# A change to a kernel

A Trainium2 kernel in raw Bass for eight cores. Each change is traced through the code before it is run; then its result is given, and at the end why.

## The inputs

From the reference program:

~~~python
kernel_name = 'mk_recurrent_d2_jaxref_r8_a1a90c'
~~~

The reference program's inputs, by name, type and shape, before any split over the cores:

~~~text
L0_attn_x: float32 [4, 1024, 128]
L0_attn_g1: float32 [128]
L0_attn_b1: float32 [128]
L0_attn_Wqkv_a: float32 [128, 384]
L0_attn_bqkv_a: float32 [384]
L0_attn_Wp_a: float32 [128, 128]
L0_attn_bp_a: float32 [128]
L0_attn_Wqkv_s: float32 [128, 384]
L0_attn_bqkv_s: float32 [384]
L0_attn_Wo_s: float32 [128, 128]
L0_attn_bo_s: float32 [128]
L0_attn_Wo: float32 [128, 128]
L0_attn_bo: float32 [128]
L0_attn_gm: float32 [128]
L0_attn_bm: float32 [128]
L0_attn_W1: float32 [128, 512]
L0_attn_b1m: float32 [512]
L0_attn_W2: float32 [512, 128]
L0_attn_b2m: float32 [128]
L0_ffn_W_fc: float32 [512, 128]
L0_ffn_ln_w: float32 [512]
L0_ffn_ln_b: float32 [512]
L0_ffn_W_proj: float32 [128, 512]
L1_attn_wq: float32 [1024, 128]
L1_attn_wk: float32 [1024, 128]
L1_attn_wv: float32 [1024, 128]
L1_attn_wo: float32 [128, 1024]
L1_ffn_w_gate: float32 [352, 128]
L1_ffn_w_up: float32 [352, 128]
L1_ffn_w_down: float32 [128, 352]
~~~

## The kernel

This version passes the check below. Parts that the changes do not touch are left out, as marked.

~~~python
from contextlib import ExitStack
import numpy as np
import concourse.bass as bass
from concourse import mybir
F32 = mybir.dt.float32
F32R = mybir.dt.float32r
BF16 = mybir.dt.bfloat16
I32 = mybir.dt.int32
ALU = mybir.AluOpType
ACT = mybir.ActivationFunctionType
X = mybir.AxisListType.X
NB, L, C = 1, 1024, 128
NCORES, NSEQ = 8, 4
P = 128
T = L // P
H0, E0 = 16, 8
GH = 4
HH = 2 * GH
H1, E1 = 16, 64
FF, FB = 512, 4
FI = 352
QB = 16
WIN_SCALE = float(np.float32(1) / np.sqrt(np.float32(E0)))
L1_SCALE = float(E1) ** -0.5
NEG = -1e30
LN_EPS = 1e-5
C_ID, C_KLE, C_JGT, C_BLK, C_CAUS, C_SELA, C_SELB, C_HM, C_HMS, C_H4, C_PICK = (
    0, 128, 256, 384, 512, 768, 896, 1024, 1032, 1040, 1044)
C_N = 1046
W_QKVA, W_QKVS, W_PA, W_OS, W_O, W_1, W_2, W_FC, W_PROJ = 0, 384, 768, 896, 1024, 1152, 1664, 2176, 2688
W_N = 3200
V_G1, V_B1, V_BQA, V_BKA, V_BQS, V_BKS, V_BPA, V_BOS, V_GM, V_BM, V_B1M, V_LNW, V_LNB = (
    0, 1, 2, 3, 4, 5, 6, 7, 8, 9, 10, 14, 18)
V_N = 22
R_BV, R_BO, R_B2 = 0, 256, 384
R_N = 512
JOBS = (
# ... lines 38 to 46 left out
JOB = {name: k for k, (name, _, _) in enumerate(JOBS)}
def drained_count(k):
    return sum(1 for _, e, _ in JOBS[:k + 1] if e == JOBS[k][1])
def before_on_pair(k):
    return max((i for i in range(k) if JOBS[i][2] == JOBS[k][2]), default=None)
class Signal:
    def __init__(self, sem, per_seq, before=0):
        self.sem, self.per_seq, self.before = sem, per_seq, before
    def __call__(self, b, count):
        return self.sem, b * self.per_seq + (self.before + count)
TQ = T // 2
SLOTS = (3, 2, 1, 0)
WIDTH = [2 * P * (j + 1) for j in range(TQ)]
P_AT = [sum(WIDTH[:j]) for j in range(TQ)]
GROUPS = (((4, 2), (5, 2)), ((6, 3), (2, 1)), ((7, 3), (3, 1)), ((0, 0),), ((1, 0),))
NG = len(GROUPS)
NPT = 3
VH = 4
X_AT = {1: "w0", 2: "w1", 3: "w2", 4: "xqT", 5: "gu0", 6: "gu1", 7: "gu2", 8: "gu3", 13: "hqT0", 14: "hqT1", 15: "hqT2"}
X_JOBS = list(X_AT.values()) + ["down"]
HALF = TQ // 2 * FI
WN = 2 * 3 * P + FI
FP4_STEPS = 18
def program(nc, x, head_w, wv_t, wo_t, wtab, vtab, rtab, ctab, w_gate, w_up, w_down, out):
    with ExitStack() as ctx:
        def sb(name, shape, dt=F32):
            return ctx.enter_context(nc.sbuf_tensor(name, shape, dt))
        def sem(name):
            return ctx.enter_context(nc.semaphore(name))
        def sig(name, per_seq, before=0):
            return Signal(sem(name), per_seq, before)
# ... lines 78 to 81 left out
        hmask = cst[:, C_HM:C_HM + HH]
        hmask_s = cst[:, C_HMS:C_HMS + HH]
        gmask = cst[:, C_H4:C_H4 + GH]
        ident_b = sb("ident_b", [P, P], BF16)
        causal_b = sb("causal_b", [P, 2 * P], BF16)
        sel = [cst[:, C_SELA:C_SELA + P], cst[:, C_SELB:C_SELB + P]]
        neg = sb("neg", [P, P])
        mhalf = sb("mhalf", [P, T])
        bqa_m = sb("bqa_m", [P, HH])
        bqs_s = sb("bqs_s", [P, 1])
        bqs_neg = sb("bqs_neg", [P, 1])
# ... lines 93 to 103 left out
        st = sb("st", [P, 8, T])
        hst = sb("hst", [P, 5, T])
        xnT = sb("xnT", [P, L])
        xaT = sb("xaT", [P, L])
        sumT = sb("sumT", [P, L])
        x1 = sb("x1", [P, T, C])
        s0 = sb("s0", [P, T, C])
        gate = sb("gate", [P, T, C])
        xc = sumT[:, :].rearrange("p (t c) -> p t c", t=T)
        wnat = xn[:, 0:2 * 3, :].rearrange("p (k t) c -> p k t c", k=2)
        wdn_rest = sb("wdn_rest", [P, FI - 2 * P])
        wstage = ((xn[:, :, :].rearrange("p t c -> p (t c)"), slice(0, T * C)), (wdn_rest[:, :], slice(T * C, WN)))
        probs = sb("probs", [P, 12 * 512])
        quarter = [probs[:, k * 512:(k + 1) * 512].rearrange("p (j r) -> p j r", j=GH) for k in range(12)]
        pr, am, ext = quarter[0:3] + quarter[11:12], quarter[7:10], quarter[10]
        ptc, ptp = quarter[3:5] + quarter[7:8], quarter[5:7] + quarter[8:9]
        h_sq = quarter[0:7] + quarter[11:12]
        nmx = sb("nmx", [P, 4, GH])
        den = sb("den", [P, 4, GH])
        rdn = sb("rdn", [P, 4, GH])
        red = sb("red", [P, P])
        poke = sb("poke", [P, 4])
        red2 = sb("red2", [P, P])
        hw = sb("hw", [P, H1 // 2, 2, C])
        wv = sb("wv", [P, H1 * E1])
        wo = sb("wo", [P, H1, C])
        nm1 = sb("nm1", [P, 2, TQ])
        dn1 = sb("dn1", [P, 2, TQ])
        rd1 = sb("rd1", [P, 2, TQ])
        qsc = sb("qsc", [P, 2, 4 * (WN // QB)])
        sg = sb("sg", [P, 2, FI])
        qfm = [w[:, :, :] for w in (x1, s0, gate)]
        with ExitStack() as layer0:
            def sb0(name, shape, dt=F32):
                return layer0.enter_context(nc.sbuf_tensor(name, shape, dt))
            wts = sb0("wts", [P, W_N])
            wfc = wts[:, W_FC:W_FC + FF]
            wproj = wts[:, W_PROJ:W_PROJ + FF].rearrange("p (f n) -> p f n", f=FB)
            big = sb0("big", [P, 8 * L])
            big0, big1 = big[:, 0:4 * L], big[:, 4 * L:8 * L]
            qam = big[:, :].rearrange("p (n j r) -> p n j r", n=T, j=HH)
            h1T = big0[:, :].rearrange("p (f r) -> p f r", f=FB)
            hid = big0[:, :].rearrange("p (t n) -> p t n", t=T)
            hidT = big1[:, :].rearrange("p (f r) -> p f r", f=FB)
            work = sb0("work", [P, 10 * L])
            kaT, qf, kf, z0, z1, z2, z3, interT, ktok_, state_ = (work[:, k * L:(k + 1) * L] for k in range(10))
            ktok, state = (w.rearrange("p (t c) -> p t c", t=T) for w in (ktok_, state_))
            val = sb0("val", [P, T, 2 * C])
            rdenT = kaT
            winT = sb0("winT", [P, L])
            linT = sb0("linT", [P, L])
            vdiff = interT.rearrange("p (t c) -> p t c", t=T)
        if True:
            def sb1(name, shape, dt=F32):
                return ctx.enter_context(nc.sbuf_tensor(name, shape, dt))
# ... lines 159 to 162 left out
            G = sb1("G", [P, H1, C])
# ... lines 164 to 173 left out
        xdq = xa[:, 0:TQ, :]
        x1q = s0[:, 0:TQ, :]
        pair = [ctx.enter_context(nc.psum_tensor(f"pair{i}", [P, 2, 512], F32)) for i in range(4)]
        def flat(k):
            return pair[k][:, :, :].rearrange("p a n -> p (a n)")
        def tiles(k):
            return flat(k).rearrange("p (t n) -> p t n", n=P)
        def jflat(name):
            return flat(JOBS[JOB[name]][2])
        def jtiles(name):
            return tiles(JOBS[JOB[name]][2])
        def bank(n):
            return pair[n // 2][:, n % 2, :]
# ... lines 187 to 218 left out
        qfm_ready = sig("qfm_ready", T)
        win_pv = sig("win_pv", 32)
        win_out = sig("win_out", T)
        lin_a = sig("lin_a", 32)
        lin_am = sig("lin_am", 32)
        lin_pv = sig("lin_pv", 32)
        lin_out = sig("lin_out", T)
        fc_full = sig("fc_filled", T)
        fc_gelu = sig("fc_gelu", T)
# ... lines 228 to 269 left out
        def drained(eng, b, name):
            k = JOB[name]
            eng.wait_ge(*(by_v if JOBS[k][1] == "v" else by_a)(b, drained_count(k)))
        def scores_of(j):
            return (bank(1), bank(0), flat(1), flat(0))[j][:, 0:WIDTH[j]]
        def t_bank(p, g):
            return bank(4 + (p * (NG + 1) + g) % 2)
        def v_bank(m):
            at = bank(4 + m % 2) if m < 4 else bank(2)
            return at.rearrange("p (t h e) -> p t h e", t=2, h=VH)
        def v_tiles(m):
            return vhl[m // 4 % 2][:, 2 * (m % 4):2 * (m % 4) + 2, :, :]
# ... lines 282 to 300 left out
        def _(pool):
# ... lines 302 to 305 left out
            def rstd(b, k, dst, src):
                pool.wait_ge(*stat_in(b, k + 1))
                pool.tensor_tensor(dst, src, mhalf[:, :], ALU.pow).then_inc(rstd_out.sem, 1)
            def first_norms(b):
                rstd(b, 0, st[:, 3, :], st[:, 2, :])
                rstd(b, 1, st[:, 5, :], st[:, 4, :])
# ... lines 312 to 320 left out
            for b in range(NB):
                steps = [0]
                def step(ins):
                    steps[0] += 1
                    ins.then_inc(p_own.sem, 1)
                def link(ins):
                    step(ins)
                    pool.wait_ge(*p_own(b, steps[0]))
                drained(pool, b, "v1")
                pool.tensor_tensor(vdiff[:, 1:T, :], val[:, 1:T, 0:C], val[:, 0:T - 1, 0:C], ALU.subtract)\
                    .then_inc(vdiff_ready.sem, 1)
                pool.tensor_tensor(xa[:, :, :], xn[:, :, :], row[:, R_BO:R_BO + C].unsqueeze(1)
                                   .broadcast_to([P, T, C]), ALU.add).then_inc(xb_ready.sem, 1)
                def mask_queries(n):
                    if n == 0:
                        pool.wait_ge(*feat(b, 2))
                    if n >= 3:
                        pool.wait_ge(*lin_a(b, 4 * (n - 2)))
                    pool.tensor_tensor(qfm[n % 3], qf[:, n * P:(n + 1) * P].unsqueeze(1).broadcast_to([P, HH, P]),
                                       hmask.unsqueeze(2).broadcast_to([P, HH, P]), ALU.mult)\
                        .then_inc(qfm_ready.sem, 1)
                for s in range(4 * T):
                    if s in (12, 18, 24):
                        mask_queries((s - 12) // 6)
                    pool.wait_ge(*win_rden(b, s + 1))
                    p = pr[s % 4]
                    pool.tensor_tensor(p[:, :, :], p[:, :, :],
                                       rdn[:, s % 4, :].unsqueeze(2).broadcast_to([P, GH, P]),
                                       ALU.mult).then_inc(win_norm.sem, 1)
                for n in range(3, T):
                    mask_queries(n)
                rstd(b, 2, hst[:, 4, :], hst[:, 3, :])
                pick = [cst[:, C_PICK + k:C_PICK + k + 1] for k in range(2)]
                fown = [0]
                def flink(ins):
                    fown[0] += 1
                    ins.then_inc(f_own, 1)
                    pool.wait_ge(f_own, fown[0])
                def own_blocks(dst, src):
                    flink(pool.tensor_scalar(tmp[:, 0:TQ, :], src[:, 0::2, :], pick[0], None, ALU.mult))
                    flink(pool.tensor_scalar(tmp[:, TQ:T, :], src[:, 1::2, :], pick[1], None, ALU.mult))
                    return pool.tensor_tensor(dst, tmp[:, 0:TQ, :], tmp[:, TQ:T, :], ALU.add)
                fp4_chain = (5.0, "double", 3.5, "add", 2.5, "add", "double", "sum",
                             0.75, "step", 1.25, "step", 1.75, "step")
                def fp4_step(part, n):
# ... lines 366 to 368 left out
                    b3 = lambda ap: ap.rearrange("p (n q) -> p n q", q=QB)
                    scale = lambda k: qsc[:, k, part * nb:part * nb + size // QB].unsqueeze(2)\
                        .broadcast_to([P, size // QB, QB])
                    if n == 0:
                        pool.wait_ge(fp4_abs, 2 * (part + 1))
# ... lines 374 to 395 left out
                for n in range(FP4_STEPS):
# ... lines 397 to 406 left out
                    fp4_step(0, n)
                own_blocks(x1q, x1).then_inc(x1q_ready, 1)
                for part in range(1, 4):
                    for n in range(FP4_STEPS):
                        fp4_step(part, n)
        @block.scalar
        def _(act):
# ... lines 414 to 425 left out
            for b in range(NB):
                def full(name):
                    act.wait_ge(*filled(b, JOB[name] + 1))
                full("xaT")
                act.activation(xaT[:, :], jflat("xaT"), ACT.Identity, bias=vec[:, V_B1:V_B1 + 1],
                               scale=vec[:, V_G1:V_G1 + 1]).then_inc(by_a.sem, 1)
                def features(job, neg_part, pos_part, bias, minus_bias, scale):
                    full(job)
                    act.activation(neg_part[:, :], jflat(job), ACT.Relu, bias=minus_bias, scale=-scale)\
                       .then_inc(feat_neg.sem, 1)
                    act.activation(pos_part[:, :], jflat(job), ACT.Relu, bias=bias, scale=scale).then_inc(by_a.sem, 1)
                    act.wait_ge(*feat_neg(b, 1 if job == "ks" else 2))
                    act.activation(neg_part[:, :], neg_part[:, :], ACT.Exp, scale=-1.0).then_inc(feat_exp.sem, 1)
                features("ks", z2, z3, vec[:, V_BKS:V_BKS + 1], bks_neg[:, 0:1], 1.0)
                full("qa")
                for j in range(HH):
                    ins = act.activation(qam[:, 0:T // 2, j, :], jtiles("qa")[:, 0:T // 2, :], ACT.Identity,
                                         bias=bqa_m[:, j:j + 1], scale=hmask_s[:, j:j + 1])
                ins.then_inc(by_a.sem, 1)
                features("qs", z0, z1, bqs_s[:, 0:1], bqs_neg[:, 0:1], WIN_SCALE)
                full("ktok")
                act.activation(ktok[:, :, :], jtiles("ktok"), ACT.Copy).then_inc(by_a.sem, 1)
                def copy_transposed(s):
                    act.wait_ge(*win_tr(b, s + 1))
                    if s >= 3:
                        act.wait_ge(*win_pv(b, s - 2))
                    act.activation(ptp[s % 3][:, :, :].rearrange("p j r -> p (j r)"), bank(4 + s % 2), ACT.Copy)\
                       .then_inc(win_pc.sem, 1)
                for s in range(4 * T):
# ... lines 455 to 459 left out
                    S = pair[s % 2][:, :, :].rearrange("p a n -> p (a n)").rearrange("p (j k) -> p j k", j=GH)
                    for j in range(GH):
                        ins = act.activation(pr[s % 4][:, j, :], S[:, j, P:2 * P], ACT.Exp,
                                             bias=nmx[:, s % 4, j:j + 1], accum_out=den[:, s % 4, j:j + 1])
                    ins.then_inc(win_exp.sem, 1)
                for s in range(4 * T - 3, 4 * T):
                    copy_transposed(s)
                full("inter")
                act.activation(interT[:, P:L], jflat("inter")[:, P:L], ACT.Copy).then_inc(by_a.sem, 1)
                for t in range(T):
                    act.wait_ge(*fc_full(b, t + 1))
                    act.activation(hid[:, t, :], bank(4 + t % 2), ACT.Gelu, accum_out=hst[:, 0, t:t + 1])\
                       .then_inc(fc_gelu.sem, 1)
                act.wait_ge(*hid_mean(b, 1))
                for t in range(T):
                    ins = act.activation(h_sq[t].rearrange("p j r -> p (j r)"), hid[:, t, :], ACT.Square, bias=hst[:, 1, t:t + 1],
                                         accum_out=hst[:, 2, t:t + 1])
                ins.then_inc(hid_sq.sem, 1)
                def drain_fT(f):
                    full(f"fT_{f}")
                    act.activation(hidT[:, f, :], jflat(f"fT_{f}"), ACT.Identity,
                                   bias=vec[:, V_LNB + f:V_LNB + f + 1],
                                   scale=vec[:, V_LNW + f:V_LNW + f + 1]).then_inc(by_a.sem, 1)
                full("sumT")
                act.activation(sumT[:, :], jflat("sumT"), ACT.Identity, bias=bsum[:, 0:1]).then_inc(by_a.sem, 1)
                act.wait_ge(wstage_in, 16 * 6)
                for dst, func in ((fa, ACT.Abs), (fs, ACT.Sign)):
# ... lines 487 to 491 left out
                full("ffn")
                act.activation(gate[:, :, :], jtiles("ffn"), ACT.Silu).then_inc(by_a.sem, 1)
                full("hT")
                act.activation(xaT[:, :], jflat("hT"), ACT.Identity, bias=vec[:, V_BM:V_BM + 1],
                               scale=vec[:, V_GM:V_GM + 1]).then_inc(by_a.sem, 1)
                for f in range(FB):
                    full(f"w1_{f}")
                    act.activation(h1T[:, f, :], jflat(f"w1_{f}"), ACT.Gelu,
                                   bias=vec[:, V_B1M + f:V_B1M + f + 1]).then_inc(by_a.sem, 1)
                for n, at in enumerate((2, 3, 6, 7)):
                    act.wait_ge(g_full, n + 1)
                    act.activation(G[:, 4 * n:4 * n + 4, :].rearrange("p h c -> p (h c)"), bank(at), ACT.Copy)\
                       .then_inc(g_ready, 1)
                drained(act, b, "x1T")
                act.activation(x_hi, xnT[:, :], ACT.Copy).then_inc(x_hi_ready, 1)
                act.wait_ge(xq_full, 1)
                act.activation(xqT[:, :], bank(6), ACT.Copy).then_inc(xq_ready, 1)
                def y_hi_part(i):
                    act.wait_ge(y_full, i + 1)
                    act.activation(y_hi, bank(3), ACT.Copy, scale=L1_SCALE).then_inc(y_hi_ready, 1)
                def exp(i, n):
                    j = SLOTS[n]
                    act.wait_ge(s_max, i * TQ + n + 1)
                    act.activation(pb[i % 2][:, P_AT[j]:P_AT[j] + WIDTH[j]], scores_of(j), ACT.Exp,
                                   bias=nm1[:, i % 2, j:j + 1], accum_out=dn1[:, i % 2, j:j + 1]).then_inc(s_exp, 1)
                def pt_hi_part(p, g):
                    n = p * NG + g
                    act.wait_ge(t_full, n + 1)
                    if n >= NPT:
                        act.wait_ge(pv_done, n - NPT + 1)
                    act.activation(pt_hi[n % NPT][:, P:5 * P], t_bank(p, g), ACT.Copy).then_inc(t_hi, 1)
                def v_hi_part(m):
                    act.wait_ge(v_full, m + 1)
                    if m // 4 >= 2:
                        act.wait_ge(pv_done, (m // 4 - 1) * VH * NG)
                    act.activation(v_tiles(m)[:, :, :, 0:E1], v_bank(m), ACT.Copy).then_inc(v_hi, 1)
                def rdenT_part(p):
                    act.wait_ge(r_full, p + 1)
                    if p:
                        act.wait_ge(o_ready, p)
                    act.activation(rdT[:, :], t_bank(p, NG), ACT.Copy).then_inc(rT_ready, 1)
# ... lines 533 to 557 left out
                def fp4_parts(part):
                    act.wait_ge(fp4_done, part)
                    if part == 1:
                        src, size = xnq.rearrange("p t n -> p (t n)"), TQ * C
                        act.wait_ge(xnq_ready, 1)
                    else:
                        src, size = hh[:, (part - 2) * 2:(part - 1) * 2, :].rearrange("p t n -> p (t n)"), HALF
                        act.wait_ge(x_by_v, 2 * (part - 1))
                    act.activation(fa[:, 0:size], src, ACT.Abs).then_inc(fp4_abs, 1)
                    act.activation(fs[:, 0:size], src, ACT.Sign).then_inc(fp4_abs, 1)
# ... lines 568 to 598 left out
        def _(dve):
            own = [0]
            def bc(ap, n):
                return ap.unsqueeze(2).broadcast_to([P, ap.shape[1], n])
            def bcm(ap, n):
                return ap.unsqueeze(1).broadcast_to([P, n, ap.shape[1]])
            def slink(ins):
                own[0] += 1
                ins.then_inc(v_own, 1)
                dve.wait_ge(v_own, own[0])
# ... lines 609 to 621 left out
            def center(link, b, k, src):
                for step in range(5):
                    center_step(link, src, step)
                dve.wait_ge(*rstd_out(b, k + 1))
            def fp4_scales(link, part, *srcs):
                at = part * (WN // QB)
                first = at
                for src in srcs:
                    n = src.shape[1] * src.shape[2] // QB
                    link(dve.tensor_reduce(qsc[:, 0, at:at + n], src.rearrange("p t (n q) -> p (t n) q", q=QB), X,
                                           ALU.max, apply_absolute_value=True))
                    at += n
                sc, rs = qsc[:, 0, first:at], qsc[:, 1, first:at]
                link(dve.tensor_scalar(sc, sc, 1.0 / 6.0, 1e-12, ALU.mult, ALU.max))
                link(dve.reciprocal(rs, sc))
                dve.tensor_scalar(sc, sc, 0.5, None, ALU.mult).then_inc(fp4_scale, 1)
            def scale_xn(link, b):
                dve.wait_ge(*rstd_out(b, 1))
                dve.tensor_tensor(xn[:, :, :], xc[:, :, :], bc(st[:, 3, :], C), ALU.mult).then_inc(xn_ready.sem, 1)
                link(dve.tensor_tensor(st[:, 1, :], st[:, 3, :], st[:, 3, :], ALU.mult))
                link(dve.scalar_tensor_tensor(st[:, 7, :], st[:, 6, :], 1.0 / C, st[:, 1, :], ALU.mult, ALU.mult))
                dve.tensor_scalar(st[:, 4, :], st[:, 7, :], LN_EPS, None, ALU.add).then_inc(stat_in.sem, 1)
            def scale_xa(b):
                dve.wait_ge(*rstd_out(b, 2))
                dve.wait_ge(*xn_ready(b, 1))
                dve.tensor_tensor(xa[:, :, :], xn[:, :, :], bc(st[:, 5, :], C), ALU.mult).then_inc(xn_ready.sem, 1)
# ... lines 648 to 665 left out
            for b in range(NB):
                own[0] = 0
                def link(ins):
                    own[0] += 1
                    ins.then_inc(v_own, 1)
                    dve.wait_ge(v_own, setup_steps + own[0])
                def full(name):
                    dve.wait_ge(*filled(b, JOB[name] + 1))
# ... lines 674 to 681 left out
                for k, (pos_part, ee, ff) in enumerate(((z3, z2, kf), (z1, z0, qf))):
                    if k:
                        full("xnT")
                        dve.tensor_copy(xnT[:, :], jflat("xnT")).then_inc(by_v.sem, 1)
                    dve.wait_ge(*feat_exp(b, k + 1))
                    dve.scalar_tensor_tensor(ff[:, :], ee[:, :], 0.0001, pos_part[:, :], ALU.add, ALU.add)\
# ... lines 688 to 693 left out
                def beside_window(s):
                    if s == 4:
                        full("kv")
                        dve.tensor_tensor(tmp[:, 0:T - 1, :], jtiles("kv")[:, 0:T - 1, :],
                                          bcm(cst[:, C_BLK:C_BLK + P], T - 1), ALU.mult).then_inc(by_v.sem, 1)
                    if s == 5:
                        drained(dve, b, "kv")
                        link(dve.tensor_copy(state[:, 1, :], tmp[:, 0, :]))
                    n = s - 4
                    if 2 <= n < T:
                        if n > 2:
                            dve.wait_ge(*state_step(b, n - 2))
                        dve.tensor_tensor(state[:, n, :], state[:, n - 1, :], tmp[:, n - 1, :], ALU.add)\
                           .then_inc(state_step.sem, 1)
                    if s == T + 4:
                        dve.wait_ge(*feat(b, 2))
                        link(dve.tensor_tensor_scan(z0[:, :], kf[:, :], kf[:, :], 0.0, ALU.add, ALU.bypass))
                    if s == T + 5:
                        dve.tensor_tensor(z2[:, :], z0[:, :], qf[:, :], ALU.mult).then_inc(feat.sem, 1)
                def scores_there(s):
                    dve.wait_ge(*win_scores(b, s + 1))
                def win_front(s):
                    n = s // 4
                    S = pair[s % 2][:, :, :].rearrange("p a n -> p (a n)").rearrange("p (j k) -> p j k", j=GH)
                    if s < 4:
                        scores_there(s)
                        own[0] += 1
                        dve.memset(poke[:, s:s + 1], 0.0).then_inc(v_own, 1)
                    before = S[:, :, 0:P] if n else bcm(neg[:, :], GH)
                    link(dve.copy_predicated(S[:, :, P:2 * P], bcm(cst[:, C_JGT:C_JGT + P].bitcast(I32), GH), before))
                    dve.tensor_reduce(nmx[:, s % 4, :], S[:, :, P:2 * P], X, ALU.max, negate=True)\
                       .then_inc(win_max.sem, 1)
                def win_recip(s):
                    dve.wait_ge(*win_exp(b, s + 1))
                    dve.reciprocal(rdn[:, s % 4, :], den[:, s % 4, :]).then_inc(win_rden.sem, 1)
                def win_mask(s):
                    dve.wait_ge(*win_pc(b, s + 1))
                    if s >= 3:
                        dve.wait_ge(*win_pv(b, s - 2))
                    if s + 4 < 4 * T:
                        scores_there(s + 4)
                    dve.tensor_tensor(ptc[s % 3][:, :, :], ptp[s % 3][:, :, :], bcm(cst[:, C_KLE:C_KLE + P], GH),
                                      ALU.mult).then_inc(win_pt.sem, 1)
                def pick(n):
                    link(dve.tensor_tensor(ext[:, :, :], bank(6 + n % 2).rearrange("p (j r) -> p j r", j=GH),
                                           bc(gmask, P), ALU.mult))
                    return ext[:, :, :].rearrange("p j r -> p r j")
                def win_extract(n):
                    dve.wait_ge(*win_pv(b, 4 * n + 4))
                    dve.tensor_reduce(winT[:, n * P:(n + 1) * P], pick(n), X, ALU.add).then_inc(win_out.sem, 1)
                for s in range(4 * T + 6):
                    if 4 <= s < 4 * T + 4:
                        win_mask(s - 4)
                    if s < 4 * T:
                        win_front(s)
                    if 1 <= s <= 4 * T:
                        win_recip(s - 1)
                    if s >= 9 and s % 4 == 1:
                        win_extract(s // 4 - 2)
                    beside_window(s)
                def lin_evac(s):
                    dve.wait_ge(*lin_a(b, s + 1))
                    if s >= 3:
                        dve.wait_ge(*lin_pv(b, s - 2))
                    dve.tensor_tensor(am[s % 3][:, :, :], bank(s % 4).rearrange("p (j r) -> p j r", j=GH),
                                      bcm(cst[:, C_KLE:C_KLE + P], GH), ALU.mult).then_inc(lin_am.sem, 1)
                def lin_extract(n):
                    at = slice(n * P, (n + 1) * P)
                    dve.wait_ge(*lin_pv(b, 4 * n + 4))
                    link(dve.tensor_reduce(red[:, :], pick(n), X, ALU.add))
                    src = red
                    if n:
                        link(dve.tensor_tensor(red2[:, :], red[:, :], interT[:, at], ALU.add))
                        src = red2
                    dve.tensor_tensor(linT[:, at], src[:, :], rdenT[:, at], ALU.mult).then_inc(lin_out.sem, 1)
                full("den")
                dve.tensor_scalar(z1[:, :], jflat("den"), 1e-6, None, ALU.add).then_inc(by_v.sem, 1)
                for s in range(4 * T + 3):
                    if s < 4 * T:
                        lin_evac(s)
                    if s == 9:
                        drained(dve, b, "inter")
                    if s % 4 == 1 and s // 4 < T:
                        at = slice(s // 4 * P, (s // 4 + 1) * P)
                        if s == 1:
                            drained(dve, b, "den")
                        own[0] += 1
                        dve.reciprocal(rdenT[:, at], z1[:, at]).then_inc(v_own, 1)
                    if s >= 6 and s % 4 == 2 and s // 4 - 1 < T:
                        lin_extract(s // 4 - 1)
                    if s == 10:
                        dve.wait_ge(*fc_gelu(b, T))
                        dve.tensor_scalar(hst[:, 1, :], hst[:, 0, :], -1.0 / FF, None, ALU.mult)\
                           .then_inc(hid_mean.sem, 1)
                    if s == 14:
                        dve.wait_ge(wstage_in, 16 * 6)
                        fp4_scales(link, 0, xn[:, :, :], wdn_rest[:, :].unsqueeze(1))
                    if s == 24:
                        dve.wait_ge(*hid_sq(b, 1))
                        dve.tensor_scalar(hst[:, 3, :], hst[:, 2, :], 1.0 / FF, LN_EPS, ALU.mult, ALU.add)\
                           .then_inc(stat_in.sem, 1)
                    if s == 27:
                        dve.wait_ge(*rstd_out(b, 3))
                    if 27 <= s < 27 + T:
                        t = s - 27
                        dve.tensor_scalar(hid[:, t, :], hid[:, t, :], hst[:, 1, t:t + 1], hst[:, 4, t:t + 1],
                                          ALU.add, ALU.mult).then_inc(hid_norm.sem, 1)
                full("mixed")
                dve.wait_ge(*xb_ready(b, 1))
                dve.tensor_tensor(s0[:, :, :], jtiles("mixed"), xa[:, :, :], ALU.add).then_inc(by_v.sem, 1)
                drained(dve, b, "mixed")
                center(link, b, 3, s0[:, :, :])
                dve.tensor_tensor(xa[:, :, :], xc[:, :, :], bc(st[:, 3, :], C), ALU.mult).then_inc(xn_ready.sem, 1)
                link(dve.tensor_tensor(s0[:, :, :], s0[:, :, :], bcm(row[:, R_B2:R_B2 + C], T), ALU.add))
                drained(dve, b, "ffn")
                link(dve.tensor_tensor(tmp[:, :, :], s0[:, :, :], gate[:, :, :], ALU.mult))
                link(dve.tensor_tensor(s0[:, :, :], tmp[:, :, :], xs[:, :, :], ALU.add))
                full("mlp")
                dve.tensor_tensor(tmp[:, :, :], jtiles("mlp"), gate[:, :, :], ALU.mult).then_inc(by_v.sem, 1)
                drained(dve, b, "mlp")
                link(dve.tensor_tensor(x1[:, :, :], tmp[:, :, :], s0[:, :, :], ALU.add))
                center(link, b, 4, x1[:, :, :])
                dve.tensor_tensor(xn[:, :, :], xc[:, :, :], bc(st[:, 3, :], C), ALU.mult).then_inc(xn_ready.sem, 1)
                dve.wait_ge(*xn_ready(b, 4))
                full("x1T")
                dve.tensor_copy(xnT[:, :], jflat("x1T")).then_inc(by_v.sem, 1)
                drained(dve, b, "x1T")
                dve.wait_ge(x_hi_ready, 1)
                dve.tensor_tensor(x_lo, xnT[:, :], x_hi, ALU.subtract).then_inc(x_lo_ready, 1)
                def y_lo_part(i):
                    dve.wait_ge(y_hi_ready, i + 1)
                    dve.scalar_tensor_tensor(y_lo, bank(3), L1_SCALE, y_hi, ALU.mult, ALU.subtract)\
                       .then_inc(y_lo_ready, 1)
                def row_max(i, n):
                    j = SLOTS[n]
                    dve.wait_ge(s_full, i * TQ + n + 1)
                    dve.tensor_reduce(nm1[:, i % 2, j:j + 1], scores_of(j), X, ALU.max, negate=True).then_inc(s_max, 1)
                def row_rden(i):
                    dve.wait_ge(s_exp, (i + 1) * TQ)
                    dve.reciprocal(rd1[:, i % 2, :], dn1[:, i % 2, :]).then_inc(r_ready, 1)
                def out_part(p):
                    dve.wait_ge(rT_ready, p + 1)
                    dve.wait_ge(pv_done, (p + 1) * NG)
                    if p >= 2:
                        dve.wait_ge(o_done, p - 1)
                    dve.tensor_tensor(oT[p % 2][:, :], bank(6), rdT[:, :], ALU.mult).then_inc(o_ready, 1)
                def pt_lo_part(p, g):
                    n = p * NG + g
                    dve.wait_ge(t_hi, n + 1)
                    dve.tensor_tensor(pt_lo[n % NPT][:, P:5 * P], t_bank(p, g), pt_hi[n % NPT][:, P:5 * P],
                                      ALU.subtract).then_inc(t_lo, 1)
                def v_lo_part(m):
                    dve.wait_ge(v_hi, m + 1)
                    v = v_tiles(m)
                    dve.tensor_tensor(v[:, :, :, E1:2 * E1], v_bank(m), v[:, :, :, 0:E1], ALU.subtract)\
                       .then_inc(v_lo, 1)
                def ffn_part(i):
                    if i == 0:
                        dve.wait_ge(xnq_ready, 1)
                        fp4_scales(link, 1, xnq)
                    if i == 7:
                        fp4_scales(link, 2, hh[:, 0:2, :])
                    if i == 10:
                        fp4_scales(link, 3, hh[:, 2:4, :])
                    if i in X_AT and X_AT[i].startswith("gu"):
                        t = int(X_AT[i][2])
                        dve.wait_ge(x_by_a, X_JOBS.index(X_AT[i]) + 1)
                        dve.tensor_tensor(hh[:, t, :], bank(5)[:, 0:FI], sg[:, t % 2, :], ALU.mult).then_inc(x_by_v, 1)
# ... lines 862 to 892 left out
        def _(pe):
            def mm(o, lhsT, rhs, start=True, stop=True, **kw):
                return pe.matmul(o, lhsT, rhs, start=start, stop=stop, **kw)
            pe.wait_ge(loaded, 16 * 4)
            pe.wait_ge(pool_const, 3)
            pe.wait_ge(abs_sums, 2)
            mm(bank(7)[:, 0:2], ones[:, :], rsum[:, :]).then_inc(set_pe, 1)
            for b in range(NB):
                def begin(name):
                    k = before_on_pair(JOB[name])
                    if k is not None:
                        drained(pe, b, JOBS[k][0])
                def end(ins):
                    ins.then_inc(filled.sem, 1)
                def transpose_tiles(name, src):
                    begin(name)
                    for t in range(T):
                        ins = pe.transpose(jtiles(name)[:, t, :], src[:, t, :], ident)
                    end(ins)
                def wide(name, lhsT, rhs):
                    begin(name)
                    for a in range(2):
                        ins = mm(jflat(name)[:, a * 512:(a + 1) * 512], lhsT, rhs[:, a * 512:(a + 1) * 512])
                    end(ins)
# ... lines 917 to 924 left out
                transpose_tiles("xnT", xn)
# ... lines 926 to 947 left out
                for s in range(4 * T + 5):
# ... lines 949 to 952 left out
                    if s < 4 * T:
# ... lines 954 to 957 left out
                        S = pair[s % 2][:, :, :].rearrange("p a n -> p (a n)").rearrange("p (j k) -> p j k", j=GH)
# ... lines 959 to 964 left out
                    if 0 <= t < 4 * T:
                        pe.wait_ge(*win_norm(b, t + 1))
                        if t >= 2:
                            pe.wait_ge(*win_pc(b, t - 1))
                        for j in range(GH):
                            ins = pe.transpose(bank(4 + t % 2)[:, j * P:(j + 1) * P], pr[t % 4][:, j, :], ident)
                        ins.then_inc(win_tr.sem, 1)
                    u = s - 5
                    if 0 <= u < 4 * T:
                        n, g = u // 4, u % 4
                        pe.wait_ge(*win_pt(b, u + 1))
                        if u == 4:
                            pe.wait_ge(*vdiff_ready(b, 1))
                        if g == 0 and n >= 2:
                            pe.wait_ge(*win_out(b, n - 1))
                        o = bank(6 + n % 2)[32 * g:32 * g + 32, :]
                        ch = slice(32 * g, 32 * g + 32)
                        own_part = ptc[u % 3][:, :, :].rearrange("p j r -> p (j r)")
                        whole = ptp[u % 3][:, :, :].rearrange("p j r -> p (j r)")
                        if n:
                            mm(o, vdiff[:, n, ch], own_part, stop=False)
                            ins = mm(o, val[:, n - 1, ch], whole, start=False)
                        else:
                            ins = mm(o, val[:, n, ch], own_part)
                        ins.then_inc(win_pv.sem, 1)
                pe.wait_ge(*feat(b, 3))
                pe.wait_ge(*win_exp(b, 4 * T))
                wide("den", cst[:, C_BLK:C_BLK + P], z2)
                pe.wait_ge(*win_out(b, T))
                begin("inter")
                pe.wait_ge(*state_step(b, T - 2))
                for n in range(1, T):
                    ins = mm(jtiles("inter")[:, n, :], state[:, n, :], qf[:, n * P:(n + 1) * P])
                end(ins)
                for s in range(4 * T + 2):
                    if s < 4 * T:
                        n, g = s // 4, s % 4
                        rows, j0 = slice(64 * (g // 2), 64 * (g // 2) + 64), GH * (g % 2)
                        if s >= 4:
                            pe.wait_ge(*lin_am(b, s - 3))
                        if g == 0:
                            pe.wait_ge(*qfm_ready(b, n + 1))
                        mm(bank(s % 4), kf[rows, n * P:(n + 1) * P],
                           qfm[n % 3][rows, j0:j0 + GH, :].rearrange("p j r -> p (j r)"))\
                            .then_inc(lin_a.sem, 1)
                    if s < T:
                        if s >= 2:
                            pe.wait_ge(*fc_gelu(b, s - 1))
                        elif s == 0:
                            pe.wait_ge(tern_ready, 2)
                            drained(pe, b, "den")
                            drained(pe, b, "xnT")
                        mm(bank(4 + s % 2), xnT[:, s * P:(s + 1) * P], wfc).then_inc(fc_full.sem, 1)
                    u = s - 2
                    if 0 <= u:
                        n, g = u // 4, u % 4
                        pe.wait_ge(*lin_am(b, u + 1))
                        if g == 0 and n >= 2:
                            pe.wait_ge(*lin_out(b, n - 1))
                        elif u == 0:
                            drained(pe, b, "inter")
                        mm(bank(6 + n % 2)[32 * g:32 * g + 32, :], val[:, n, C + 32 * g:C + 32 * g + 32],
                           am[u % 3][:, :, :].rearrange("p j r -> p (j r)")).then_inc(lin_pv.sem, 1)
                pe.wait_ge(*lin_out(b, T))
                begin("sumT")
                for a in range(2):
                    at = slice(a * 512, (a + 1) * 512)
                    o = jflat("sumT")[:, at]
                    mm(o, wts[:, W_PA:W_PA + C], winT[:, at], stop=False)
                    ins = mm(o, wts[:, W_OS:W_OS + C], linT[:, at], start=False)
                end(ins)
                def transpose_hidden(f):
                    begin(f"fT_{f}")
                    for t in range(T):
                        ins = pe.transpose(jtiles(f"fT_{f}")[:, t, :], hid[:, t, f * P:(f + 1) * P], ident)
                    end(ins)
                pe.wait_ge(*hid_norm(b, T))
# ... lines 1042 to 1044 left out
                for t in range(T):
                    ins = mm(jtiles("mixed")[:, t, :], sumT[:, t * P:(t + 1) * P], wts[:, W_O:W_O + C])
                end(ins)
                for f in range(1, FB):
# ... lines 1049 to 1051 left out
                for t in range(T):
                    for f in range(FB):
                        ins = mm(jtiles("ffn")[:, t, :], hidT[:, f, t * P:(t + 1) * P], wproj[:, f, :],
                                 start=(f == 0), stop=(f == FB - 1))
                end(ins)
# ... lines 1057 to 1078 left out
                def proj_y(i):
                    if i:
                        pe.wait_ge(s_exp, (i - 1) * TQ + 2)
                    mm(bank(3), G[:, i, :], xqT[:, :]).then_inc(y_full, 1)
                def scores(i, n):
                    j = SLOTS[n]
# ... lines 1085 to 1088 left out
                    if n == 1 and i:
                        pe.wait_ge(v_lo, min(4 + i, 16))
                    if n >= 2:
                        pe.wait_ge(s_exp, i * TQ + 1)
                    w = WIDTH[j]
                    S = scores_of(j)
# ... lines 1095 to 1102 left out
                def project_v(m):
                    if m >= 4:
                        pe.wait_ge(s_exp, (m - 4) * TQ + 2)
                    elif m >= 2:
                        pe.wait_ge(v_lo, m - 1)
                    for a in range(2):
                        t = 2 * (m % 4) + a
                        ins = mm(v_bank(m)[:, a, :, :].rearrange("p h e -> p (h e)"), xnT[:, t * P:(t + 1) * P],
                                 wv[:, m // 4 * VH * E1:(m // 4 + 1) * VH * E1])
                    ins.then_inc(v_full, 1)
                def transposes(p, g):
                    n = p * NG + g
                    pe.wait_ge(s_exp, p * TQ + (TQ - min(j for _, j in GROUPS[g])))
                    if g < 2:
                        if g == 1 and p:
# ... lines 1118 to 1128 left out
                def transpose_rden(p):
                    pe.wait_ge(r_ready, p + 1)
                    pe.wait_ge(t_lo, (p + 1) * NG - 1)
                    for j in range(TQ):
                        ins = pe.transpose(t_bank(p, NG)[:, j * P:(j + 1) * P],
                                           rd1[:, p % 2, j:j + 1].broadcast_to([P, P]), ident)
                    ins.then_inc(r_full, 1)
# ... lines 1136 to 1154 left out
                def project_out(p):
                    pe.wait_ge(o_ready, p + 1)
                    for t in range(TQ):
                        ins = mm(bank(7)[:, t * C:(t + 1) * C], oT[p % 2][:, t * P:(t + 1) * P], wo[:, p, :],
                                 start=(p == 0 and t == 0), skip_group_check=True)
                    ins.then_inc(o_done, 1)
                def ffn_drained(i):
                    if i in X_AT:
                        pe.wait_ge(x_by_a, X_JOBS.index(X_AT[i]) + 1)
                        if X_AT[i].startswith("gu"):
                            pe.wait_ge(x_by_v, int(X_AT[i][2]) + 1)
# ... lines 1166 to 1247 left out
def kernel(**inputs):
# ... lines 1249 to 1266 left out
    def ctab(half):
        first, second = one * (half == 0), one * (half == 1)
        tri, full = (f > p) * np.float32(NEG), np.full((P, P), np.float32(NEG))
        return np.concatenate([
            (p == f) * one, (p <= f) * one, (f > p) * one, (p // E0 == f // E0) * one,
            tri if half == 0 else tri * 0, full if half == 0 else tri,
            (p == f) * first, (p == f) * second,
            (p % 64 // E0 == f[:, 0:HH]) * one, (p % 64 // E0 == f[:, 0:HH]) * np.float32(WIN_SCALE),
            (p % 32 // E0 == f[:, 0:GH]) * one, np.full((P, 1), first), np.full((P, 1), second)],
            axis=1).astype(np.float32)
# ... lines 1277 to 1283 left out
    args = [nc.dram_tensor(k, v.shape, mybir.dt.from_np(v.dtype), kind="ExternalInput").ap()
            for k, v in maps[0].items()]
    args.append(nc.dram_tensor("out", (TQ * P, C), F32, kind="ExternalOutput").ap())
# ... lines 1287 to 1291 left out
~~~

## The check

Each version is built for the chip and then run in the instruction-level simulator with its race detector on. The run must end, and the outputs must be finite and agree with the reference within bounds. A version can fail by a data race, a semaphore race, a deadlock, NaN or inf, wrong values, a read of memory that it has not written, or a refusal by the build. The simulator fills memory that was never written with NaN and refuses most reads of bytes that still belong to an earlier tile.

## Change 1, to the kernel above

~~~diff
--- before.py
+++ after.py
@@ -115,9 +115,10 @@
         wstage = ((xn[:, :, :].rearrange("p t c -> p (t c)"), slice(0, T * C)), (wdn_rest[:, :], slice(T * C, WN)))
         probs = sb("probs", [P, 12 * 512])
         quarter = [probs[:, k * 512:(k + 1) * 512].rearrange("p (j r) -> p j r", j=GH) for k in range(12)]
-        pr, am, ext = quarter[0:3] + quarter[11:12], quarter[7:10], quarter[10]
+        pr, ext = quarter[0:3] + quarter[11:12], quarter[10]
+        am = quarter[0:8]
         ptc, ptp = quarter[3:5] + quarter[7:8], quarter[5:7] + quarter[8:9]
-        h_sq = quarter[0:7] + quarter[11:12]
+        h_sq = quarter[8]
         nmx = sb("nmx", [P, 4, GH])
         den = sb("den", [P, 4, GH])
         rdn = sb("rdn", [P, 4, GH])
@@ -132,7 +133,7 @@
         rd1 = sb("rd1", [P, 2, TQ])
         qsc = sb("qsc", [P, 2, 4 * (WN // QB)])
         sg = sb("sg", [P, 2, FI])
-        qfm = [w[:, :, :] for w in (x1, s0, gate)]
+        qfm = [w[:, 0:GH, :] for w in (x1, s0, gate)]
         with ExitStack() as layer0:
             def sb0(name, shape, dt=F32):
                 return layer0.enter_context(nc.sbuf_tensor(name, shape, dt))
@@ -336,8 +337,8 @@
                         pool.wait_ge(*feat(b, 2))
                     if n >= 3:
                         pool.wait_ge(*lin_a(b, 4 * (n - 2)))
-                    pool.tensor_tensor(qfm[n % 3], qf[:, n * P:(n + 1) * P].unsqueeze(1).broadcast_to([P, HH, P]),
-                                       hmask.unsqueeze(2).broadcast_to([P, HH, P]), ALU.mult)\
+                    pool.tensor_tensor(qfm[n % 3], qf[:, n * P:(n + 1) * P].unsqueeze(1).broadcast_to([P, GH, P]),
+                                       gmask.unsqueeze(2).broadcast_to([P, GH, P]), ALU.mult)\
                         .then_inc(qfm_ready.sem, 1)
                 for s in range(4 * T):
                     if s in (12, 18, 24):
@@ -472,7 +473,7 @@
                        .then_inc(fc_gelu.sem, 1)
                 act.wait_ge(*hid_mean(b, 1))
                 for t in range(T):
-                    ins = act.activation(h_sq[t].rearrange("p j r -> p (j r)"), hid[:, t, :], ACT.Square, bias=hst[:, 1, t:t + 1],
+                    ins = act.activation(h_sq.rearrange("p j r -> p (j r)"), hid[:, t, :], ACT.Square, bias=hst[:, 1, t:t + 1],
                                          accum_out=hst[:, 2, t:t + 1])
                 ins.then_inc(hid_sq.sem, 1)
                 def drain_fT(f):
@@ -753,9 +754,9 @@
                     beside_window(s)
                 def lin_evac(s):
                     dve.wait_ge(*lin_a(b, s + 1))
-                    if s >= 3:
-                        dve.wait_ge(*lin_pv(b, s - 2))
-                    dve.tensor_tensor(am[s % 3][:, :, :], bank(s % 4).rearrange("p (j r) -> p j r", j=GH),
+                    if s >= 8:
+                        dve.wait_ge(*lin_pv(b, 4 * (s // 4) - 4))
+                    dve.tensor_tensor(am[s % 8][:, :, :], bank(s % 4).rearrange("p (j r) -> p j r", j=GH),
                                       bcm(cst[:, C_KLE:C_KLE + P], GH), ALU.mult).then_inc(lin_am.sem, 1)
                 def lin_extract(n):
                     at = slice(n * P, (n + 1) * P)
@@ -996,35 +997,33 @@
                 for n in range(1, T):
                     ins = mm(jtiles("inter")[:, n, :], state[:, n, :], qf[:, n * P:(n + 1) * P])
                 end(ins)
-                for s in range(4 * T + 2):
-                    if s < 4 * T:
-                        n, g = s // 4, s % 4
-                        rows, j0 = slice(64 * (g // 2), 64 * (g // 2) + 64), GH * (g % 2)
-                        if s >= 4:
-                            pe.wait_ge(*lin_am(b, s - 3))
-                        if g == 0:
-                            pe.wait_ge(*qfm_ready(b, n + 1))
-                        mm(bank(s % 4), kf[rows, n * P:(n + 1) * P],
-                           qfm[n % 3][rows, j0:j0 + GH, :].rearrange("p j r -> p (j r)"))\
-                            .then_inc(lin_a.sem, 1)
-                    if s < T:
-                        if s >= 2:
-                            pe.wait_ge(*fc_gelu(b, s - 1))
-                        elif s == 0:
+                for n in range(T + 1):
+                    if n < T:
+                        pe.wait_ge(*qfm_ready(b, n + 1))
+                        if n:
+                            pe.wait_ge(*lin_am(b, 4 * n))
+                        for g in range(4):
+                            rows = slice(32 * g, 32 * g + 32)
+                            mm(bank(g), kf[rows, n * P:(n + 1) * P],
+                               qfm[n % 3][rows, :, :].rearrange("p j r -> p (j r)")).then_inc(lin_a.sem, 1)
+                        if n >= 2:
+                            pe.wait_ge(*fc_gelu(b, n - 1))
+                        elif n == 0:
                             pe.wait_ge(tern_ready, 2)
                             drained(pe, b, "den")
                             drained(pe, b, "xnT")
-                        mm(bank(4 + s % 2), xnT[:, s * P:(s + 1) * P], wfc).then_inc(fc_full.sem, 1)
-                    u = s - 2
-                    if 0 <= u:
-                        n, g = u // 4, u % 4
-                        pe.wait_ge(*lin_am(b, u + 1))
-                        if g == 0 and n >= 2:
-                            pe.wait_ge(*lin_out(b, n - 1))
-                        elif u == 0:
+                        mm(bank(4 + n % 2), xnT[:, n * P:(n + 1) * P], wfc).then_inc(fc_full.sem, 1)
+                    m = n - 1
+                    if m >= 0:
+                        pe.wait_ge(*lin_am(b, 4 * n))
+                        if m >= 2:
+                            pe.wait_ge(*lin_out(b, m - 1))
+                        elif m == 0:
                             drained(pe, b, "inter")
-                        mm(bank(6 + n % 2)[32 * g:32 * g + 32, :], val[:, n, C + 32 * g:C + 32 * g + 32],
-                           am[u % 3][:, :, :].rearrange("p j r -> p (j r)")).then_inc(lin_pv.sem, 1)
+                        for g in range(4):
+                            ch = slice(32 * g, 32 * g + 32)
+                            mm(bank(6 + m % 2)[ch, :], val[:, m, C + 32 * g:C + 32 * g + 32],
+                               am[(4 * m + g) % 8][:, :, :].rearrange("p j r -> p (j r)")).then_inc(lin_pv.sem, 1)
                 pe.wait_ge(*lin_out(b, T))
                 begin("sumT")
                 for a in range(2):
~~~

### Trace

1. The hunks, in order.
- SBUF views: `am` becomes `quarter[0:8]` (was 7, 8, 9). `h_sq` becomes the single `quarter[8]` (was eight quarters). `ext` stays at 10 and `pr` at 0, 1, 2, 11.
- `qfm` views shrink from 8 to `GH` = 4 rows of x1, s0 and gate.
- Pool `mask_queries`: `gmask` replaces `hmask`, and the broadcasts are [P, 4, P].
- ACT squares: all eight write `quarter[8]`.
- DVE `lin_evac`: writes `am[s % 8]`, and waits on `lin_pv` from s = 8.
- PE linear attention: the loop of 34 steps becomes 9 trips of four scores, one `wfc` matmul and four value matmuls. The waits on `lin_am`, `fc_gelu`, `lin_out`, `den`, `xnT` and `inter` move with them. Banks 0–3, 4–5 and 6–7.

2. Do the masks select the same heads? `C_H4` holds `p % 32 // E0 == f` for f = 0..3. Partitions 32g..32g+31 hold heads 4g..4g+3, and row j of `qfm` keeps head 4g+j. The score contraction over `rows = slice(32*g, 32*g+32)` therefore gives one head per j. Previously a 64-row slice with j0 = 4*(g%2) gave the same four heads. The free size is 4*128 = 512 fp32, one bank. The values agree.

3. Are 32-row operands legal? Both operands start at 0, 32, 64 or 96, which the Trainium skill (TensorE: Matmul & The Clock Gate) lists as tile positions. Different row tiles of one tiling mode must not write one bank and 32-partition quadrant at the same time; here each g has its own bank(g). The value matmuls differ by column tile (32g) within one bank, with K = 128, as before. No fault appears in this geometry.

4. Does `am` in quarters 0–6 overwrite live window data? `pr`, `ptc` and `ptp` live there. The DVE window loop ends at s = 37, where `win_extract(37 // 4 - 2 = 7)` waits `win_pv(b, 32)`. Each `win_pv` matmul on PE waited on `win_pt`, behind which stand `win_pc`, `win_tr`, `win_norm`, `win_rden` and `win_exp`. All accesses to these quarters have finished before `lin_evac(0)`. Closed by that wait.

5. Is reuse of `am` after eight steps safe? At s = 8 the wait is `4*(8//4)-4` = 4, so the value matmuls for `am[0:4]` are complete. At s = 12 it is 8, covering `am[4:8]`; at s = 28 it is 24. The right readers are covered.

6. Is `qfm` reuse safe? `mask_queries(3)` waits `lin_a` 4, so the four score matmuls on chunk 0 are complete. n = 7 waits 20, the end of chunk 4, which used slot 1 as chunk 7 does. Closed.

7. Do banks 0–3 have the waits they had? Formerly `drained(pe, b, "den")` stood after the s = 0 score and before s = 1. Now scores g = 0..3 all precede it. If `den` lies on banks 2–3, the DVE read `jflat("den")` is unordered with the new writes. The `JOBS` table is left out. `wide("den")` after `win_exp(b, 4 * T)` hints at a score pair, whereas the drained wait just before the write of bank 4 hints at pair 2. This remains a possible race, not an established one.

8. Does the eightfold write of `quarter[8]` matter? Eight Square activations write the same bytes with no wait among them. The Trainium skill (ScalarE) says that back-to-back ACTIVATEs overlap by about 93 ns, and its PSUM page calls the ScalarE queue strict FIFO. The output is never read; only `accum_out` into distinct columns counts. Whether the detector flags this is open. These writes stand behind `act.wait_ge(*hid_mean(b, 1))`, so step 9 decides whether they are reached.

9. Who releases `hid_mean`? DVE does, at s == 10 of its linear loop, in code that the diff leaves alone: `dve.wait_ge(*fc_gelu(b, T))`. With b = 0 that needs eight gelus, each behind `fc_full(b, t + 1)`. Eight `wfc` matmuls must therefore be issued before DVE can leave s = 10. The old PE loop issued one at each of s = 0..7. The new loop issues one per chunk n. By hand:
- PE n = 0: `lin_a` reaches 4, `fc_full` 1. m = -1, so no value matmuls.
- DVE s = 0..3: `lin_am` reaches 4.
- PE n = 1: `lin_am(4)` passes; `lin_a` 8, `fc_full` 2; m = 0 waits `lin_am(4)` and the inter drain; `lin_pv` 4.
- DVE s = 4..7: `lin_am` 8; at s = 6 `lin_extract(0)` waits `lin_pv` 4, met, giving `lin_out` 1.
- PE n = 2: `lin_am(8)` passes; `lin_a` 12; `fc_gelu(1)` passes; `fc_full` 3; m = 1 gives `lin_pv` 8.
- DVE s = 8, 9: `lin_pv` 4 is met; `lin_am` 10; the inter drain at s = 9 is met.
- DVE s = 10: `lin_evac(10)` makes `lin_am` 11. `lin_extract(1)` waits `lin_pv` 8, met. Then it waits `fc_gelu` 8.
- PE n = 3: `pe.wait_ge(*lin_am(b, 4 * n))` needs 12, but the count is 11.

10. Can anything break that cycle? `lin_am` 12 comes only from `lin_evac(11)`, which follows the s = 10 block on DVE's own queue. `fc_gelu` stands at 3: ACT finished three gelus and waits `fc_full` 4. The fourth `wfc` matmul follows PE's wait for `lin_am` 12 in the same instruction stream. Is some base count carried in? `sig("fc_gelu", T)` has `before` = 0, so the target is 8, and `lin_am` likewise has no offset. No other printed line increments either semaphore. DVE waits for ACT, ACT for PE and PE for DVE, on every schedule.

11. Remaining places. The s = 14 `fp4_scales`, s = 24 `hid_sq` and s = 27 normalisation all follow s = 10 on DVE and are not reached. Neither are the squares of step 8, since `hid_mean` never rises. The tail trip n = 8 (m = 7) would be consistent: `lin_am(32)` and `lin_out(6)`.

12. Weighing. The certain fault is the three-engine cycle: `fc_gelu` ≥ 8 demanded at DVE s = 10 while PE has issued only three `wfc` matmuls and needs `lin_am` ≥ 12. The possible `den` bank race of step 7 would be met earlier, but depends on left-out lines; the write-over-write of step 8 lies behind the stall. The forecast is that the run stops in a deadlock.

Verdict before the run: it deadlocks (chance of passing: 2 in 100).

### Result

The version deadlocked.

~~~text
DeadlockException: Deadlock detected!
simulate(): machine quiescent with 42 timeline(s) still parked — deadlock:
  core 0 I-166: parked on SemWait { wait: SyncWait { sync_type: semaphore, id: 135, ant_name: Some("lin_a"), wait_mode: sem_ge_imm, wait_value: Some(16), wait_reg: None }, receive_overhead_ns: 35 }
  core 0 I-1705: parked on SemWait { wait: SyncWait { sync_type: semaphore, id: 140, ant_name: Some("fc_gelu"), wait_mode: sem_ge_imm, wait_value: Some(8), wait_reg: None }, receive_overhead_ns: 7 }
  core 0 I-2948: parked on SemWait { wait: SyncWait { sync_type: semaphore, id: 136, ant_name: Some("lin_am"), wait_mode: sem_ge_imm, wait_value: Some(12), wait_reg: None }, receive_overhead_ns: 29 }
[cut]
~~~

## Trying a fix

Step 9 found this cycle: I-1705 holds DVE for `fc_gelu` 8, I-2948 PE for `lin_am` 12; `lin_a` 16 follows them. The repair must supply eight `wfc` matmuls before DVE's wait. Steps 7 and 8 leave two unordered writes, also ordered here.

~~~diff
--- before.py
+++ after.py
@@ -474,7 +474,8 @@
                 act.wait_ge(*hid_mean(b, 1))
                 for t in range(T):
-                    ins = act.activation(h_sq.rearrange("p j r -> p (j r)"), hid[:, t, :], ACT.Square, bias=hst[:, 1, t:t + 1],
-                                         accum_out=hst[:, 2, t:t + 1])
-                ins.then_inc(hid_sq.sem, 1)
+                    if t:
+                        act.wait_ge(*hid_sq(b, t))
+                    act.activation(h_sq.rearrange("p j r -> p (j r)"), hid[:, t, :], ACT.Square, bias=hst[:, 1, t:t + 1],
+                                   accum_out=hst[:, 2, t:t + 1]).then_inc(hid_sq.sem, 1)
                 def drain_fT(f):
                     full(f"fT_{f}")
@@ -783,5 +784,5 @@
                     if s >= 6 and s % 4 == 2 and s // 4 - 1 < T:
                         lin_extract(s // 4 - 1)
-                    if s == 10:
+                    if s == 12:
                         dve.wait_ge(*fc_gelu(b, T))
                         dve.tensor_scalar(hst[:, 1, :], hst[:, 0, :], -1.0 / FF, None, ALU.mult)\
@@ -791,5 +792,5 @@
                         fp4_scales(link, 0, xn[:, :, :], wdn_rest[:, :].unsqueeze(1))
                     if s == 24:
-                        dve.wait_ge(*hid_sq(b, 1))
+                        dve.wait_ge(*hid_sq(b, T))
                         dve.tensor_scalar(hst[:, 3, :], hst[:, 2, :], 1.0 / FF, LN_EPS, ALU.mult, ALU.add)\
                            .then_inc(stat_in.sem, 1)
@@ -1003,15 +1004,17 @@
                         if n:
                             pe.wait_ge(*lin_am(b, 4 * n))
+                        else:
+                            drained(pe, b, "den")
                         for g in range(4):
                             rows = slice(32 * g, 32 * g + 32)
                             mm(bank(g), kf[rows, n * P:(n + 1) * P],
                                qfm[n % 3][rows, :, :].rearrange("p j r -> p (j r)")).then_inc(lin_a.sem, 1)
-                        if n >= 2:
-                            pe.wait_ge(*fc_gelu(b, n - 1))
-                        elif n == 0:
+                        if n == 0:
                             pe.wait_ge(tern_ready, 2)
-                            drained(pe, b, "den")
                             drained(pe, b, "xnT")
-                        mm(bank(4 + n % 2), xnT[:, n * P:(n + 1) * P], wfc).then_inc(fc_full.sem, 1)
+                        for f in range(2 * n, min(2 * n + 2, T)):
+                            if f >= 2:
+                                pe.wait_ge(*fc_gelu(b, f - 1))
+                            mm(bank(4 + f % 2), xnT[:, f * P:(f + 1) * P], wfc).then_inc(fc_full.sem, 1)
                     m = n - 1
                     if m >= 0:
~~~

Two `wfc` matmuls in each of chunks 0 to 3 give `fc_full` 8 once `lin_am` is 12, which DVE supplies at s = 11, before its moved wait at s = 12. The `den` drain now precedes all four scores, and the squares are chained, DVE waiting for all eight. Left-out users of `hid_sq`, or a race that the deadlock hid, remain the risk; the printed counts close, so a pass is likely. Chance of passing: 80 in 100.

The patched version passed the check.

The run confirms that the deadlock is gone with all hunks together; it was not run on a chip. The cause's "leave two unordered writes" is too firm: step 7 has only a possible race, and that hunk guesses at the left-out `JOBS` table. The `den` drain and the chained Square activations were not tested alone, so they may be more order than needed.

## Why change 1 failed

The rule comes from the code: each engine's queue is in order, so a count that one engine waits for must not depend on work queued behind another engine's wait that only the first engine's later work can meet. No other printed line raises these counts.

In the first kernel DVE had the same wait at s = 10, but PE issued the eight `wfc` matmuls at s = 0..7. Before the last of them PE had asked at most 5 of `lin_am`, which DVE supplies well before that wait.

Counted by hand, not run: pairing alone stops at six `wfc` matmuls, and moving the wait to s = 12 alone stops at four. A chip would hang too; the Trainium skill (Debugging Trainium Hangs) lists unsatisfiable semaphore waits as a cause.

The trace in hindsight. The forecast before the first run, a deadlock, was right. Steps 9 and 10 decided it. The counts reached there, `fc_gelu` 3 and `lin_am` 11, are from the hand count, since the message prints only the wait values.

One slip, in step 1: "9 trips of four scores, one `wfc` matmul and four value matmuls". Scores and `wfc` run in eight of the nine trips (n = 0..7), the value matmuls in eight (n = 1..8). Nothing rests on it.

The doubts of steps 7 and 8 stay open. The patched version puts the `den` drain before the scores and a wait between the squares, so its pass does not tell whether the detector would object without them.

To carry over. When a producer loop is regrouped from steps to chunks, recount, for each wait in the unchanged consumer loop, how many increments the producer can have issued by that step and whether its next one waits on a count the consumer raises later.
